# A change to a kernel

A Trainium2 kernel in raw Bass. Each change is traced through the code before it is run; then its result is given, and at the end why.

## The inputs

From the reference program:

~~~python
kernel_name = 'mk_conv_seq_d2_conv_nhwc256_87b617'
~~~

The reference program's inputs, by name, type and shape:

~~~text
x: float32 [4, 64, 64, 256]
L0_conv_norm_g: float32 [256]
L0_conv_norm_b: float32 [256]
L0_conv_in_proj_W: float32 [256, 768]
L0_conv_fwd_xproj_W: float32 [384, 64]
L0_conv_fwd_dt_W: float32 [48, 384]
L0_conv_fwd_dt_b: float32 [384]
L0_conv_fwd_A_log: float32 [384, 8]
L0_conv_fwd_D: float32 [384]
L0_conv_bwd_xproj_W: float32 [384, 64]
L0_conv_bwd_dt_W: float32 [48, 384]
L0_conv_bwd_dt_b: float32 [384]
L0_conv_bwd_A_log: float32 [384, 8]
L0_conv_bwd_D: float32 [384]
L0_conv_dw_kernel: float32 [3, 3, 1, 384]
L0_conv_pw_W: float32 [384, 384]
L0_conv_gate: float32 [384]
L0_conv_out_W: float32 [384, 256]
L0_conv_norm2_g: float32 [256]
L0_conv_norm2_b: float32 [256]
L0_conv_fuse_W1: float32 [256, 512]
L0_conv_fuse_b1: float32 [512]
L0_conv_fuse_W2: float32 [512, 256]
L0_conv_fuse_b2: float32 [256]
L1_conv_Wf: float32 [256, 32]
L1_conv_bf: float32 [32]
L1_conv_Wg: float32 [256, 32]
L1_conv_bg: float32 [32]
L1_conv_Wh: float32 [256, 256]
L1_conv_bh: float32 [256]
L1_conv_Wo: float32 [256, 256]
L1_conv_bo: float32 [256]
L1_conv_gamma: float32 [1]
~~~

## The kernel

This version passes the check below. Parts that the changes do not touch are left out, as marked.

~~~python
from contextlib import ExitStack
import concourse.bass as bass
from concourse import mybir
ALU = mybir.AluOpType
ACT = mybir.ActivationFunctionType
AX = mybir.AxisListType
F32 = mybir.dt.float32
F32R = mybir.dt.float32r
P = 128
B, H, W, C = 4, 64, 64, 256
INNER = 384
STATES = 8
RANK = 48
CK = C // 8
EPS = 1e-5
KB = C // P
CB = INNER // P
TOK = 512
TILES = B * H * W // TOK
PER_IMAGE = H * W // TOK
ROWS = TOK // W
T = 4
# ... lines 23 to 65 stand in the diff
    return tile - 1 if step in NEXT_JOBS else tile
def jobs_of(it):
    if exact(it) and it == -1:
# ... lines 69 to 72 left out
def front_job(tile, step):
    it = iteration_of(tile, step)
    return jobs_before(it) + jobs_of(it).index(step) + 1
# ... lines 76 to 79 left out
    at = jobs_of(it).index(step)
# ... lines 81 to 85 left out
    last = max(j for j in range(len(jobs)) if j % FRONT_BANKS == at)
    return jobs_before(it) - len(jobs) + last + 1, jobs[last]
def back_job(g, step):
    return len(BACK_JOBS) * g + BACK_JOBS.index(step) + 1
def emptied(g, step):
# ... lines 91 to 103 stand in the diff
    ctx = ExitStack()
    with ctx:
        def sb(name, shape, dt=F32):
            return ctx.enter_context(nc.sbuf_tensor(name, shape, dt))
        def sem(name):
            return ctx.enter_context(nc.semaphore(name))
        gamma_sb = keep["gamma"]
        ident, ones = keep["ident"], keep["ones"]
        in_w = [sb(f"in_w{i}", [P, KB, 2 * INNER], F32R) for i in range(2)]
        xproj_w = [sb(f"xproj_w{i}", [P, KB, P], F32R) for i in range(2)]
        dt_w = sb("dt_w", [P, INNER])
        pw_w = sb("pw_w", [P, CB, INNER])
        out_w = sb("out_w", [P, CB, C])
        w1 = sb("w1", [P, KB, 2 * C])
        w2 = sb("w2", [P, 2 * KB, C])
# ... lines 119 to 129 stand in the diff
        mix = sb("mix", [P, 4, CB])
        fg_bias = sb("fg_bias", [P, 1])
# ... lines 132 to 138 stand in the diff
        b2_bc = sb("b2_bc", [P, C])
        res_bc = keep["res_bc"]
        xf = sb("xf", [P, T + 1, C])
# ... lines 142 to 145 left out
        xnt = [sb(f"xnt{i}", [P, KB, 2, TOK // 2 + W], F32R) for i in range(2)]
        xp = sb("xp", [P, CB, ROWS + 2, W + 2])
        proj_sb = sb("proj_sb", [P, TOK])
# ... lines 149 to 182 stand in the diff
        stats1_ok = sem("stats1_ok")
        std1_ok = sem("std1_ok")
        front_full = sem("front_full")
# ... lines 186 to 198 stand in the diff
        stats2_ok = sem("stats2_ok")
        std2_ok = sem("std2_ok")
        bias2_ok = sem("bias2_ok")
        back_full = sem("back_full")
# ... lines 203 to 205 left out
        fg_ok = sem("fg_ok")
        v_high = sem("v_high")
        fg_stored = sem("fg_stored")
        v_stored = sem("v_stored")
# ... lines 210 to 221 left out
        def iterations(eng, body, after=2):
# ... lines 223 to 272 left out
        def _(pe):
            def turn(out, in_):
                return pe.transpose(out, in_, ident[:, :])
            def front(step, f, par):
# ... lines 277 to 330 left out
                elif kind == "pw":
                    if i == "0":
                        pe.wait_ge(front_out, front_job(f, "conv2"))
                    for cb in range(CB):
# ... lines 335 to 350 stand in the diff
                    return
                kind, i = step[:-1], int(step[-1])
                at = BACK_JOBS.index(step)
# ... lines 354 to 398 left out
                elif kind == "fg":
                    if i == 0:
                        pe.wait_ge(back_act, emptied(g, "x1t1")[1])
# ... lines 402 to 404 left out
                elif kind == "v":
                    for t in range(2):
                        for kb in range(KB):
                            t4 = 2 * i + t
# ... lines 409 to 435 stand in the diff
                        else:
                            front(step, tile, 1 - par if where == "next" else par)
            iterations(pe, body)
        @block.scalar
        def _(act):
            def front(step, f, par):
                if step == "ln1_std":
                    act.wait_ge(stats1_ok, 5 * f + 2)
                    nc.scalar.activation(std1[:, :, :], mv1[:, :, 1:2], ACT.Sqrt, bias=eps[:, :]).then_inc(std1_ok, 1)
# ... lines 445 to 449 left out
                act.wait_ge(front_full, front_job(f, job))
# ... lines 451 to 453 left out
                elif job == "xnth":
                    last = nc.scalar.activation(xnt[0][:, :, :, TOK // 2:], bank[:, 0:KB * P].rearrange(
                        "p (kb h n) -> p kb h n", kb=KB, h=2), ACT.Copy)
                elif job.startswith("inx"):
# ... lines 458 to 465 stand in the diff
                    last = nc.scalar.activation(xp[:, cb, dr * (ROWS + 1), 1:W + 1], bank[:, TOK // 2:TOK // 2 + W],
                                                ACT.Identity, scale=edge[:, bass.ds(2 * f + dr, 1)],
                                                bias=halo_bias[:, dr, cb:cb + 1])
                elif job == "proj":
                    last = nc.scalar.activation(proj_sb[:, :], bank[:, :], ACT.Identity, bias=proj_bias[:, :])
                elif job == "bct":
                    if not (exact(f) and f < 2):
                        act.wait_ge(state_ok, TILE_OPS * (f - 1))
                    src = bank[:, :].rearrange("p (t d r) -> p t d r", t=T, d=2)[:, :, :, RANK:RANK + 2 * STATES]
                    last = nc.scalar.activation(bc[:, par, :, :, :], src, ACT.Copy)
# ... lines 476 to 486 stand in the diff
                        act.wait_ge(back_dve, emptied(f - 1, f"yt{cb}")[1])
                    for dr in range(2):
                        src = xp[:, cb, 1 + dr:dr + ROWS:2, 1:W + 1].rearrange("p wr (wc dc) -> p dc wr wc", dc=2)
# ... lines 490 to 493 left out
                    last = nc.scalar.activation(q_sb[:, cb, :], bank[:, :], ACT.Silu,
                                                bias=in_bias[:, CB + cb:CB + cb + 1])
                elif job.startswith("pw"):
# ... lines 497 to 508 stand in the diff
                    act.wait_ge(stats2_ok, 5 * g + 2)
                    nc.scalar.activation(std2[:, :, :], mv2[:, :, 1:2], ACT.Sqrt, bias=eps[:, :]).then_inc(std2_ok, 1)
# ... lines 511 to 515 left out
                act.wait_ge(back_full, back_job(g, step))
                if step.startswith("h2t"):
                    nc.scalar.activation(xt[:, i, :], bank[:, :], ACT.Identity, scale=col[:, g2_c[i]:g2_c[i] + 1],
                                         bias=col[:, b2_c[i]:b2_c[i] + 1]).then_inc(back_act, 1)
                elif step.startswith("w1"):
                    nc.scalar.activation(hid[:, i, :], bank[:, :], ACT.Gelu,
                                         bias=col[:, fb1_c[i]:fb1_c[i] + 1]).then_inc(back_act, 1)
                elif step.startswith("x1t"):
                    nc.scalar.activation(xt[:, i, :], bank[:, :], ACT.Copy).then_inc(back_act, 1)
# ... lines 525 to 559 stand in the diff
                        else:
                            front(step, tile, 1 - par if where == "next" else par)
            iterations(act, body)
# ... lines 563 to 594 stand in the diff
            def norm_step(what, tile, x_in, out, n, stats, mv, std, shift, ok, std_ok):
                base = 5 * tile
                if what == "stats":
# ... lines 598 to 607 left out
                elif what == "shift":
                    dve.wait_ge(ok, base + 3)
                    last = nc.vector.scalar_tensor_tensor(shift[:, :, :], mv[:, :, 0:1], -1.0, std[:, :, :],
# ... lines 611 to 616 stand in the diff
                last.then_inc(ok, 1)
            def front(step, f, par):
                if step.startswith("ln1") and step != "ln1_std":
                    if step == "ln1_stats":
                        dve.wait_ge(x_loaded, 96 * (f + 1))
                        if not (exact(f) and f == 0):
                            dve.wait_ge(front_out, front_job(f - 1, "inx5"))
# ... lines 624 to 652 left out
            def back(step, g, par):
# ... lines 654 to 674 left out
                if step.startswith("yt"):
                    if i == 0:
                        dve.wait_ge(r_ok, CB * g + CB)
                    nc.vector.scalar_tensor_tensor(y_ch[:, i, :], bank[:, :], mix[:, 0, i:i + 1], r_sb[:, i, :],
                                                   ALU.mult, ALU.add).then_inc(y_half, 1)
                    dve.wait_ge(y_half, CB * g + i + 1)
                    nc.vector.tensor_tensor(y_ch[:, i, :], y_ch[:, i, :], q_sb[:, i, :],
                                            ALU.mult).then_inc(back_dve, 1)
                else:
                    half = xb[:, 2 * i:2 * i + 2, :].rearrange("p t c -> p (t c)")
                    if step == "out0":
                        dve.wait_ge(xb_loaded, 16 * T * (g + 1))
# ... lines 687 to 765 stand in the diff
                        due += late
                    for step, tile, where in sum(due, []):
                        if where == "back":
                            back(step, tile, 1 - par)
                        else:
                            front(step, tile, 1 - par if where == "next" else par)
            iterations(dve, body)
def prepare(nc, w, m):
    ctx = ExitStack()
    with ctx:
        def sem(name):
            return ctx.enter_context(nc.semaphore(name))
# ... lines 778 to 792 stand in the diff
        dve_ok = sem("dve_ok")
        pe_ok = sem("pe_ok")
        split_done, split_done_dve = sem("split_done"), sem("split_done_dve")
        def channels(v):
            return v.rearrange("(b p) -> p b", p=P)
        def rows(v):
            return v.rearrange("(b p) n -> p b n", p=P)
        loads = [
            (in_raw, rows(w["in_proj_W"])),
            (m["pw_w"][:, :, :], rows(w["pw_W"])), (m["out_w"][:, :, :], rows(w["out_W"])),
            (m["w1"][:, :, :], rows(w["fuse_W1"])), (m["w2"][:, :, :], rows(w["fuse_W2"])),
            (xproj_raw[:, :, 0:64], rows(w["fwd_xproj_W"])), (xproj_raw[:, :, 64:128], rows(w["bwd_xproj_W"])),
            (m["dt_w"][0:RANK, :], w["fwd_dt_W"]), (m["dt_w"][64:64 + RANK, :], w["bwd_dt_W"]),
# ... lines 806 to 809 left out
        for i, (weight, bias) in enumerate((("Wf", "bf"), ("Wg", "bg"))):
            loads.append((m["fg_w"][:, :, i * CK:(i + 1) * CK], rows(w[weight])))
# ... lines 812 to 823 stand in the diff
        n_loads = len(loads) + len(vectors)
        with nc.Block() as block:
            @block.sync
            def _(sp):
                for dst, src in loads:
# ... lines 829 to 839 stand in the diff
                pool.wait_ge(built, 2)
                nc.gpsimd.affine_select(out=ident[:, :], in_=ident[:, :], compare_op=ALU.not_equal, fill=1.0,
                                        base=0, pattern=[[-1, P]], channel_multiplier=1).then_inc(built, 1)
                nc.gpsimd.memset(m["edge"][:, 0:2 * TILES:2 * PER_IMAGE], 0.0)
                nc.gpsimd.memset(m["edge"][:, 2 * PER_IMAGE - 1:2 * TILES:2 * PER_IMAGE], 0.0).then_inc(built, 1)
            @block.scalar
            def _(act):
# ... lines 847 to 854 stand in the diff
                pe.wait_ge(loaded, 16 * n_loads)
                for jb in range(KB):
                    for cb in range(KB):
                        mm = pe.transpose(ps[0][:, (jb * KB + cb) * P:(jb * KB + cb + 1) * P],
                                          wh[:, cb, jb * P:(jb + 1) * P], ident[:, :])
                mm.then_inc(pe_ok, 1)
# ... lines 861 to 887 left out
                mm.then_inc(pe_ok, 1)
            @block.vector
# ... lines 890 to 902 stand in the diff
                for jb in range(KB):
# ... lines 904 to 907 left out
                nc.vector.tensor_copy(m["in_bias"][:, :], psB[0][:, 0:2 * CB])
                nc.vector.tensor_copy(in_gt[:, 0:2, :], psD[0][:, :].rearrange("p (cb n) -> p cb n", cb=2))
                nc.vector.tensor_copy(in_gt[:, 2, :], psD[1][:, 0:KB * P]).then_inc(split_done, 1)
                dve.wait_ge(pe_ok, 4)
# ... lines 912 to 918 stand in the diff
                    for tap in range(9):
# ... lines 920 to 926 stand in the diff
                dve.wait_ge(dve_ok, 2)
                nc.vector.tensor_tensor(mix[:, 2, :], mix[:, 3, :], mix[:, 0, :], ALU.mult)
                dve.wait_ge(pe_ok, 2)
                nc.vector.tensor_copy(m["value_w"][:, :, :].rearrange("p b c -> p (b c)"), ps[1][:, :])
                nc.vector.tensor_tensor(bo_bc, bo_bc, ps[2][:, 0:C], ALU.add).then_inc(dve_ok, 1)
                dve.wait_ge(dve_ok, 3)
                nc.vector.tensor_scalar(m["res_bc"][:, :], bo_bc, m["gamma_sb"][:, 0:1], None,
                                        ALU.mult).then_inc(dve_ok, 1)
# ... lines 935 to 943 left out
    ctx = ExitStack()
    with ctx:
        def sb(name, shape, dt=F32):
            return ctx.enter_context(nc.sbuf_tensor(name, shape, dt))
        def ps(name):
            return ctx.enter_context(nc.psum_tensor(name, [P, 512], F32))
        def sem(name):
            return ctx.enter_context(nc.semaphore(name))
        ident, ones, gamma_sb = keep["ident"], keep["ones"], keep["gamma"]
# ... lines 953 to 980 left out
        exp_ok = sem("exp_ok")
# ... lines 982 to 1199 left out
def build(nc, x, w, out):
# ... lines 1201 to 1204 left out
    with ExitStack() as ctx:
        keep = {
            "ident": ctx.enter_context(nc.sbuf_tensor("ident", [P, P], F32)),
            "ones": ctx.enter_context(nc.sbuf_tensor("ones", [P, P], F32)),
            "gamma": ctx.enter_context(nc.sbuf_tensor("gamma_sb", [P, 1], F32)),
            "res_bc": ctx.enter_context(nc.sbuf_tensor("res_bc", [P, C], F32)),
# ... lines 1211 to 1233 left out
~~~

## The check

Each version is built for the chip and then run in the instruction-level simulator with its race detector on. The run must end, and the outputs must be finite and agree with the reference within bounds. A version can fail by a data race, a semaphore race, a deadlock, NaN or inf, wrong values, a read of memory that it has not written, or a refusal by the build. The simulator fills memory that was never written with NaN and refuses most reads of bytes that still belong to an earlier tile.

## Change 1, to the kernel above

~~~diff
--- before.py
+++ after.py
@@ -23,43 +23,61 @@
 SPLIT = 3 * CK
 TICKS = 48
 OWN = {
-    0: ["dtb0"], 1: ["dtb1"], 2: ["dtb2"], 5: ["z0"], 6: ["z1"], 8: ["z2", "conv0a"], 10: ["conv0b"],
-    11: ["conv0c"], 12: ["utb0"], 13: ["conv1a"], 14: ["utb1"], 15: ["conv1b"], 16: ["utb2"], 17: ["conv1c"],
-    18: ["utb3"], 19: ["conv2a"], 20: ["conv2b"], 21: ["conv2c"], 27: ["pw0"], 29: ["pw1"], 30: ["pw2"],
+    5: ["dtb0"], 6: ["z0", "dtb1"], 7: ["z1", "dtb2"], 8: ["z2", "dtb3", "conv0a"], 10: ["conv0b"],
+    11: ["conv0c", "umb0", "umb1"], 13: ["conv1a"], 14: ["umb2", "umb3"], 15: ["conv1b"], 17: ["conv1c"],
+    19: ["conv2a"], 20: ["conv2b"], 21: ["conv2c"], 27: ["pw0"], 28: ["pw1"], 29: ["pw2"],
 }
 NEXT = {
     10: ["ln1_stats"], 11: ["ln1_mean"], 14: ["ln1_std"], 15: ["ln1_rstd"], 16: ["ln1_shift"],
-    17: ["ln1_norm"], 21: ["xnt0"], 22: ["xnt1"], 23: ["xnth"], 26: ["proj"], 28: ["bct"],
-    29: ["gd_mul", "inx0"], 31: ["inx1", "gd_sum"], 32: ["inx2"], 33: ["inx3"], 34: ["inx4"], 35: ["inx5"],
-    36: ["dtf0"], 37: ["dtf1"], 38: ["dtf2"], 42: ["utf0"], 43: ["utf1"], 44: ["utf2"], 45: ["utf3"],
+    17: ["ln1_norm"], 21: ["xnt0"], 22: ["xnt1"], 23: ["xnth"], 25: ["proj"], 27: ["bct"],
+    28: ["gd_mul"], 30: ["inx0", "inx1", "gd_sum"], 31: ["inx2", "inx3"], 32: ["xk0", "inx4"], 33: ["inx5", "xk1"],
+    34: ["dtf0"], 35: ["dtf1", "xk2"], 36: ["dtf2"], 37: ["dtf3"],
+    42: ["umf0", "umf1"], 45: ["umf2", "umf3"],
 }
 BACK = {
     2: ["yt0"], 4: ["yt1"], 6: ["yt2"], 9: ["out0"], 10: ["out1"], 11: ["ln2_stats"], 12: ["ln2_mean"],
     14: ["ln2_std"], 15: ["ln2_rstd"], 16: ["ln2_shift"], 17: ["ln2_norm"], 21: ["h2t0"], 22: ["h2t1"],
-    24: ["w10"], 25: ["w11"], 26: ["w12"], 28: ["w13"], 32: ["w20"], 34: ["w21"], 38: ["x1t0"], 39: ["x1t1"],
+    26: ["w10"], 27: ["w11"], 28: ["w12"], 29: ["w13"], 32: ["w20"], 34: ["w21"], 38: ["x1t0"], 39: ["x1t1"],
     43: ["fg0"], 44: ["v0"], 46: ["v1"],
 }
-DECAYS_AT = [3, 9, 14, 20, 26, 32, 39, 43]
+CHAINS = 2 * STATES
+SLOT = TICKS // CHAINS
+EXP_AT = {1: 1, 4: 2, 5: 3, 9: 4, 12: 5, 16: 6, 18: 7, 21: 8, 24: 9, 26: 10, 31: 11, 33: 12, 38: 13, 40: 14, 43: 15}
+EXP_FIRST = 46
+RING = 4
 def steps_in_order(*tables):
     return [s for tick in range(TICKS) for table in tables for s in table.get(tick, [])]
-NOT_PSUM = ("ln1", "ln2", "gd")
+NOT_PSUM = ("ln1", "ln2", "gd", "um")
 def psum_jobs(*tables):
     return [s.removesuffix("c") for s in steps_in_order(*tables)
             if not s.startswith(NOT_PSUM) and not (s.startswith("conv") and s[-1] in "ab")]
 NEXT_JOBS, OWN_JOBS, FRONT_JOBS = psum_jobs(NEXT), psum_jobs(OWN), psum_jobs(OWN, NEXT)
 BACK_JOBS = psum_jobs(BACK)
 LAG = 1
-FRONT_BANKS, BACK_BANKS, DECAY_BANKS = 3, 2, 3
+FRONT_BANKS, BACK_BANKS, STATE_BANKS = 3, 2, 3
 BY_DVE = ("yt", "out", "w2", "v")
 SPLIT_JOBS = 3
-PAIR_OPS = [["p1a"], ["p1b", "s1a"], ["s1b", "p2a", "y1a"], ["p2b", "s2a", "y1b"], ["p3a", "s2b", "y2a"],
-            ["p3b", "y3a", "y2b", "y3b"]]
-PAIR_LIST = [op for tick in PAIR_OPS for op in tick]
-PAIRS = STATES // 2
-FIRST_OPS = 2
-DIR_OPS = PAIRS * len(PAIR_LIST) + FIRST_OPS
-TILE_OPS = 2 * DIR_OPS
-FILLS = 6
+FIRST_HALF = ["p1", "s1", "y1", "p2"]
+SECOND_HALF = ["s2", "y2", "p3", "y3"]
+def slot_ops(q):
+    ops = []
+    for i in range(4):
+        ops.append((q, FIRST_HALF[i]))
+        if q == 0 and i < 2:
+            ops.append((0, f"e{i}"))
+        if q > 0:
+            ops.append((q - 1, SECOND_HALF[i]))
+    if q == STATES + 1:
+        ops += [(1, "e0"), (1, "e1")]
+    if q == CHAINS - 1:
+        ops += [(q, op) for op in SECOND_HALF]
+    return ops
+TILE_LIST = [op for q in range(CHAINS) for op in slot_ops(q)]
+TILE_OPS = len(TILE_LIST)
+def part_of_slot(q, j):
+    ops = slot_ops(q)
+    cut = [len(ops) * i // SLOT for i in range(SLOT + 1)]
+    return ops[cut[j]:cut[j + 1]]
 def exact(k):
     return isinstance(k, int)
 def iteration_of(tile, step):
@@ -91,13 +109,12 @@
     dve = step.startswith(BY_DVE)
     same = [s for s in BACK_JOBS if s.startswith(BY_DVE) == dve]
     return dve, len(same) * g + same.index(step) + 1
-def state_op(k, d, pair, op):
-    at = PAIR_LIST.index(op) + 1
-    if pair > 0:
-        at += FIRST_OPS
-    else:
-        at += (PAIR_LIST.index(op) >= 1) + (PAIR_LIST.index(op) >= 3)
-    return TILE_OPS * k + DIR_OPS * d + pair * len(PAIR_LIST) + at
+def state_op(k, q, op):
+    return TILE_OPS * k + TILE_LIST.index((q, op)) + 1
+def chain_done(k, q, op):
+    return state_op(k, q, op) if q >= 0 else state_op(k - 1, q + CHAINS, op)
+def multiplied(f, d, t):
+    return 2 * T * f + T * d + t + 1
 def token_of(d, j):
     return j if d == 0 else T - 1 - j
 def layer0(nc, keep, x, w, f_d, g_d, v_d, xres_d):
@@ -119,11 +136,10 @@
         fg_w = sb("fg_w", [P, KB, 2 * CK])
         value_w = sb("value_w", [P, KB, C])
         conv_w = sb("conv_w", [P, CB, 9, P])
-        n_cols = 4 * KB + 5 * CB + 4 + KB
+        n_cols = 4 * KB + 3 * CB + 4 + KB
         col = sb("col", [P, n_cols])
         at = iter(range(n_cols))
         g1_c, b1_c, g2_c, b2_c = ([next(at) for _ in range(KB)] for _ in range(4))
-        dtb_c = [[next(at) for _ in range(CB)] for _ in range(2)]
         df_c, db_c, gate_c = ([next(at) for _ in range(CB)] for _ in range(3))
         fb1_c = [next(at) for _ in range(4)]
         bh_c = [next(at) for _ in range(KB)]
@@ -132,7 +148,9 @@
         in_bias = sb("in_bias", [P, 2 * CB])
         proj_bias = sb("proj_bias", [P, 1])
         halo_bias = sb("halo_bias", [P, 2, CB])
-        decay = sb("decay", [P, CB, 2, STATES])
+        rates = sb("rates", [P, 2, STATES, INNER])
+        dtb_row = sb("dtb_row", [2, 2, INNER], F32R)
+        two = sb("two", [2, P], F32R)
         taps = sb("taps", [P, CB, 9])
         eps = sb("eps", [P, 1])
         edge = sb("edge", [P, 2 * TILES])
@@ -149,34 +167,38 @@
         bc = sb("bc", [P, 2, T, 2, 2 * STATES])
         bcm = sb("bcm", [P, 2, 2, 2, STATES])
         direct = sb("direct", [P, 2, 2, 2, 1])
-        dt = sb("dt", [P, 2, CB, TOK])
-        ut = sb("ut", [P, CB, TOK])
+        dt = sb("dt", [P, 2, T, INNER])
+        x_win = sb("x_win", [P, T, INNER])
         u = sb("u", [P, 2, T, INNER])
         gel = sb("gel", [P, 2, TOK])
         q_sb = sb("q_sb", [P, CB, TOK])
         r_sb = sb("r_sb", [P, CB, TOK])
-        dec = sb("dec", [P, 2, 2, CB, 3, P])
-        p_st = sb("p_st", [P, 2, INNER])
-        s_st = sb("s_st", [P, 2, INNER])
+        dec = sb("dec", [P, RING, T - 1, INNER])
         y_tok = sb("y_tok", [P, 2, T, INNER])
         y_ch = sb("y_ch", [P, CB, TOK])
         conv_sb = y_ch
+        x_ch = y_ch
         xb = sb("xb", [P, T, C])
         stats2 = sb("stats2", [P, T, 6])
         mv2 = sb("mv2", [P, T, 2])
         std2 = sb("std2", [P, T, 1])
         shift2 = sb("shift2", [P, T, 1])
-        h2 = sb("h2", [P, T, C])
         xt = sb("xt", [P, KB, TOK])
         hid = sb("hid", [P, 2 * KB, TOK])
-        fg_raw = sb("fg_raw", [P, TOK])
+        h2 = hid[:, 0:2, :].rearrange("p i (t c) -> p (i t) c", t=2)
+        v_st = hid[:, :, :].bitcast(F32R).rearrange("p (i t) c -> p i t c", i=2)
+        fg_raw = gel[:, 0, :]
         fg_hi = sb("fg_hi", [P, TOK], F32R)
         fg_lo = sb("fg_lo", [P, TOK], F32R)
-        v_st = sb("v_st", [P, 2, 2, 2 * C], F32R)
         psF = [ctx.enter_context(nc.psum_tensor(f"psF{i}", [P, 512], F32)) for i in range(FRONT_BANKS)]
         psB = [ctx.enter_context(nc.psum_tensor(f"psB{i}", [P, 512], F32)) for i in range(BACK_BANKS)]
-        psD = [ctx.enter_context(nc.psum_tensor(f"psD{i}", [P, 512], F32)) for i in range(DECAY_BANKS)]
+        psS = ctx.enter_context(nc.psum_tensor("psS", [P, STATE_BANKS, 512], F32))
+        rates_loaded = sem("rates_loaded")
         prepare(nc, w, locals())
+        def blocks(a):
+            return a.rearrange("p (a b) -> p a b", a=STATE_BANKS)
+        def state(q):
+            return blocks(psS[:, q % RING, 0:INNER]) if q % RING < 3 else psS[:, :, INNER:512]
         x_tok = x.rearrange("b (j wr dr) (wc dc) c -> (b j) dr dc wr wc c", wr=ROWS // 2, dr=2, dc=2)
         x_row = x.rearrange("b h w c -> (b h) w c")
         x_loaded = sem("x_loaded")
@@ -186,13 +208,14 @@
         front_out = sem("front_out")
         split_ok = sem("split_ok")
         halo_ok = sem("halo_ok")
+        rates_ok = sem("rates_ok")
         u_mul = sem("u_mul")
+        arg_ok = sem("arg_ok")
         direct_ok = sem("direct_ok")
         skip_ok = sem("skip_ok")
         gel_ok = sem("gel_ok")
         r_ok = sem("r_ok")
-        dec_ok = sem("dec_ok")
-        dec_full = sem("dec_full")
+        exp_ok = sem("exp_ok")
         state_ok = sem("state_ok")
         y_half = sem("y_half")
         xb_loaded = sem("xb_loaded")
@@ -335,16 +358,15 @@
                         mm = pe.matmul(bank[:, :], pw_w[:, cb, int(i) * P:int(i) * P + P], conv_sb[:, cb, :],
                                        start=cb == 0, stop=cb == CB - 1)
                 elif step.startswith("dt"):
-                    d, cb = "fb".index(step[2]), int(step[3])
+                    d, t = "fb".index(step[2]), int(step[3])
                     r0 = 64 * d
-                    mm = pe.matmul(bank[:, :], dt_w[r0:r0 + RANK, cb * P:(cb + 1) * P],
-                                   proj_sb[r0:r0 + RANK, :], start=True, stop=True)
-                elif step.startswith("ut"):
-                    d, t = "fb".index(step[2]), int(step[3])
-                    if t == 0:
-                        pe.wait_ge(u_mul, 6 * f + 3 * (d + 1))
-                    for cb in range(CB):
-                        mm = turn(bank[:, cb * P:(cb + 1) * P], ut[:, cb, t * P:(t + 1) * P])
+                    pe.matmul(bank[:, 0:INNER], proj_sb[r0:r0 + RANK, t * P:(t + 1) * P],
+                              dt_w[r0:r0 + RANK, :], start=True, stop=False)
+                    mm = pe.matmul(bank[:, 0:INNER], two[:, :], dtb_row[:, d, :], start=False, stop=True)
+                elif kind == "xk":
+                    pe.wait_ge(front_out, front_job(f, f"inx{2 * int(i) + 1}"))
+                    for t in range(T):
+                        mm = turn(bank[:, t * P:(t + 1) * P], x_ch[:, int(i), t * P:(t + 1) * P])
                 mm.then_inc(front_full, 1)
             def back(step, g, par):
                 if step.startswith(NOT_PSUM):
@@ -409,27 +431,8 @@
                             mm = pe.matmul(bank[:, t * C:(t + 1) * C], xt[:, kb, t4 * P:(t4 + 1) * P],
                                            value_w[:, kb, :], start=kb == 0, stop=kb == KB - 1)
                 mm.then_inc(back_full, 1)
-            def turn_decays(k, par, pair8, j):
-                d, pair, n = pair8 // PAIRS, pair8 % PAIRS, j % 2
-                step = j // 2
-                q = 2 * PAIRS * k + pair8
-                pe.wait_ge(dec_ok, 2 * CB * q + CB * (n + 1))
-                ops = ["p1a", "p1b", "p2a", "p2b", "p3a", "p3b"]
-                if j >= DECAY_BANKS:
-                    pe.wait_ge(state_ok, state_op(k, d, pair, ops[j - DECAY_BANKS]))
-                elif pair8 > 0:
-                    b8 = pair8 - 1
-                    pe.wait_ge(state_ok, state_op(k, b8 // PAIRS, b8 % PAIRS, ops[j - DECAY_BANKS]))
-                elif not (exact(k) and k == 0):
-                    pe.wait_ge(state_ok, state_op(k - 1, 1, PAIRS - 1, ops[j - DECAY_BANKS]))
-                slot = step if d == 0 else 2 - step
-                for cb in range(CB):
-                    mm = turn(psD[j % DECAY_BANKS][:, cb * P:(cb + 1) * P], dec[:, pair8 % 2, n, cb, slot, :])
-                mm.then_inc(dec_full, 1)
             def body(k, par, part):
                 for tick, todo in ticks(k, part):
-                    if part not in ("front", "back"):
-                        turn_decays(k, par, tick // 6, tick % 6)
                     for step, tile, where in todo:
                         if where == "back":
                             back(step, tile, 1 - par)
@@ -458,8 +461,8 @@
                     cb, dr = int(job[-1]) // 2, int(job[-1]) % 2
                     if job == "inx0":
                         act.wait_ge(halo_ok, f + 1)
-                        if not (exact(f) and f == 0):
-                            act.wait_ge(u_mul, 6 * f)
+                    nc.scalar.activation(x_ch[:, cb, dr * 256:(dr + 1) * 256], bank[:, 0:TOK // 2], ACT.Identity,
+                                         bias=in_bias[:, cb:cb + 1])
                     dst = xp[:, cb, 1 + dr:dr + ROWS:2, 1:W + 1].rearrange("p wr (wc dc) -> p dc wr wc", dc=2)
                     nc.scalar.activation(dst, bank[:, 0:TOK // 2].rearrange(
                         "p (dc wr wc) -> p dc wr wc", dc=2, wr=ROWS // 2), ACT.Identity, bias=in_bias[:, cb:cb + 1])
@@ -476,11 +479,11 @@
                 elif job.startswith("conv"):
                     last = nc.scalar.activation(conv_sb[:, int(job[-1]), :], bank[:, :], ACT.Copy)
                 elif job.startswith("dt"):
-                    d, cb = "fb".index(job[2]), int(job[3])
-                    if not (exact(f) and f == 0):
-                        act.wait_ge(u_mul, 6 * (f - 1) + 3 * (d + 1))
-                    last = nc.scalar.activation(dt[:, d, cb, :], bank[:, :], ACT.Silu,
-                                                bias=col[:, dtb_c[d][cb]:dtb_c[d][cb] + 1])
+                    d, t = "fb".index(job[2]), int(job[3])
+                    if t == 0 and not (exact(f) and f == 0):
+                        act.wait_ge(u_mul, multiplied(f - 1, d, T - 1))
+                        act.wait_ge(arg_ok, CHAINS * (f - 1) + STATES * (d + 1))
+                    last = nc.scalar.activation(dt[:, d, t, :], bank[:, 0:INNER], ACT.Silu)
                 elif job.startswith("z"):
                     cb = int(job[-1])
                     if not (exact(f) and f == 0):
@@ -497,12 +500,15 @@
                     cb = int(job[-1])
                     if not (exact(f) and f == 0 and cb < 2):
                         act.wait_ge(r_ok, CB * f + cb - 1)
+                    if cb == 0 and not (exact(f) and f < 2):
+                        act.wait_ge(fg_ok, f - 1)
                     last = nc.scalar.activation(gel[:, cb % 2, :], bank[:, :], ACT.Gelu)
-                elif job.startswith("ut"):
-                    d, t = "fb".index(job[2]), int(job[3])
-                    if t == 0 and not (exact(f) and f == 0):
-                        act.wait_ge(state_ok, TILE_OPS * (f - 1) + DIR_OPS * (d + 1))
-                    last = nc.scalar.activation(u[:, d, t, :], bank[:, 0:INNER], ACT.Copy)
+                elif job.startswith("xk"):
+                    if job == "xk0" and not (exact(f) and f == 0):
+                        act.wait_ge(u_mul, multiplied(f - 1, 1, T - 1))
+                    i = int(job[-1])
+                    last = nc.scalar.activation(x_win[:, :, i * P:(i + 1) * P],
+                                                bank[:, :].rearrange("p (t c) -> p t c", t=T), ACT.Copy)
                 last.then_inc(front_out, 1)
             def back(step, g, par):
                 if step == "ln2_std":
@@ -525,35 +531,34 @@
                 elif step == "fg0":
                     if not (exact(g) and g == 0):
                         act.wait_ge(fg_stored, 96 * g)
+                    act.wait_ge(r_ok, CB * TILES if exact(g) and g == TILES - 1 else CB * (g + 2))
                     nc.scalar.activation(fg_raw[0:2 * CK, :], bank[0:2 * CK, :], ACT.Identity,
                                          bias=fg_bias[0:2 * CK, :]).then_inc(back_act, 1)
                     act.wait_ge(back_act, emptied(g, step)[1])
                     nc.scalar.activation(fg_hi[0:2 * CK, :], fg_raw[0:2 * CK, :], ACT.Copy).then_inc(fg_high, 1)
                 elif step.startswith("v"):
-                    if i == 0 and not (exact(g) and g == 0):
-                        act.wait_ge(v_stored, 32 * g)
                     nc.scalar.activation(v_st[:, i, :, 0:C], bank[:, :].rearrange("p (t c) -> p t c", t=2),
                                          ACT.Copy).then_inc(v_high, 1)
-            def decays(k, pair8):
-                q = 2 * PAIRS * k + pair8
-                d, pair = pair8 // PAIRS % 2, pair8 % PAIRS
-                f = k + pair8 // (2 * PAIRS)
-                act.wait_ge(front_out, front_job(f, f"dt{'fb'[d]}2"))
-                if not (exact(k) and 2 * PAIRS * k + pair8 < 2):
-                    act.wait_ge(dec_full, FILLS * (q - 1))
-                first = 1 - d
-                for n in range(2):
-                    for cb in range(CB):
-                        nc.scalar.activation(dec[:, pair8 % 2, n, cb, :, :],
-                                             dt[:, d, cb, first * P:(first + 3) * P].rearrange("p (t w) -> p t w", t=3),
-                                             ACT.Exp, scale=decay[:, cb, d, 2 * pair + n:2 * pair + n + 1]
-                                             ).then_inc(dec_ok, 1)
+            def turn_rates():
+                for d, raw in enumerate((y_tok, u)):
+                    act.wait_ge(rates_loaded, 16 * (d + 1))
+                    src = raw[:, :, :, :].rearrange("p a t c -> p (a t c)").rearrange("p (c n) -> p n c", n=STATES)
+                    nc.scalar.activation(rates[:, d, :, :], src, ACT.Exp).then_inc(rates_ok, 1)
+            def decays(k, q):
+                act.wait_ge(arg_ok, CHAINS * k + q + 1)
+                if not (exact(k) and k == 0 and q < RING):
+                    act.wait_ge(state_ok, chain_done(k, q - RING, "y3"))
+                nc.scalar.activation(state(q), blocks(dec[:, q % RING, 0, :]), ACT.Exp, scale=-1.0).then_inc(exp_ok, 1)
+                nc.scalar.activation(dec[:, q % RING, 1:, :], dec[:, q % RING, 1:, :], ACT.Exp,
+                                     scale=-1.0).then_inc(exp_ok, 1)
             def body(k, par, part):
                 for tick, todo in ticks(k, part):
-                    if tick in DECAYS_AT and part != "back":
-                        slot = DECAYS_AT.index(tick)
-                        if slot == 2 * PAIRS - 1 if part == "front" else part != "tail" or slot < 2 * PAIRS - 1:
-                            decays(k, slot + 1)
+                    if exact(k) and k == -1 and tick == 30:
+                        turn_rates()
+                    if tick in EXP_AT and part not in ("front", "back"):
+                        decays(k, EXP_AT[tick])
+                    if tick == EXP_FIRST and part not in ("tail", "back"):
+                        decays(k + 1, 0)
                     for step, tile, where in todo:
                         if where == "back":
                             back(step, tile, 1 - par)
@@ -563,32 +568,39 @@
         @block.gpsimd
         def _(pool):
             def multiply(f, step):
-                d, cb = "fb".index(step[2]), int(step[3])
-                pool.wait_ge(front_out, front_job(f, step))
-                if d == 1:
-                    pool.wait_ge(front_full, front_job(f, "utf3"))
-                elif not (exact(f) and f == 0):
-                    pool.wait_ge(front_full, front_job(f - 1, "utb3"))
-                if d == 0 and cb == 0:
-                    pool.wait_ge(front_out, front_job(f, "inx5"))
-                for dr in range(2):
-                    src = xp[:, cb, 1 + dr:dr + ROWS:2, 1:W + 1].rearrange("p wr (wc dc) -> p dc wr wc", dc=2)
-                    half = slice(dr * 256, (dr + 1) * 256)
-                    last = nc.gpsimd.tensor_tensor(
-                        ut[:, cb, half].rearrange("p (dc wr wc) -> p dc wr wc", dc=2, wr=ROWS // 2),
-                        dt[:, d, cb, half].rearrange("p (dc wr wc) -> p dc wr wc", dc=2, wr=ROWS // 2),
-                        src, ALU.mult)
-                last.then_inc(u_mul, 1)
+                d, t = "fb".index(step[2]), int(step[3])
+                pool.wait_ge(front_out, front_job(f, "dtf3" if d == 0 else "dtb3"))
+                if t == 0 and not (exact(f) and f == 0):
+                    pool.wait_ge(state_ok, state_op(f - 1, STATES * (d + 1) - 1, "y3"))
+                    if d == 1:
+                        pool.wait_ge(state_ok, TILE_OPS * f)
+                nc.gpsimd.tensor_tensor(u[:, d, t, :], dt[:, d, t, :], x_win[:, t, :], ALU.mult).then_inc(u_mul, 1)
+            def exponents(k, q):
+                d, n = q // STATES, q % STATES
+                pool.wait_ge(front_out, front_job(k, f"dt{'fb'[d]}3"))
+                if not (exact(k) and k == 0 and q < RING):
+                    pool.wait_ge(state_ok, chain_done(k, q - RING, "p3"))
+                for j in range(1, T):
+                    last = nc.gpsimd.tensor_tensor(dec[:, q % RING, j - 1, :], dt[:, d, token_of(d, j), :],
+                                                   rates[:, d, n, :], ALU.mult)
+                last.then_inc(arg_ok, 1)
             def body(k, par, part):
                 for tick, todo in ticks(k, part):
                     for step, tile, where in todo:
-                        if step.startswith("dt"):
+                        if step.startswith("um"):
                             multiply(tile, step)
                         elif step == "ln2_norm":
                             pool.wait_ge(stats2_ok, 5 * tile + 5)
                             for t in range(T):
                                 last = nc.gpsimd.tensor_tensor(xb[:, t, :], xb[:, t, :], b2_bc[:, :], ALU.add)
                             last.then_inc(bias2_ok, 1)
+                    if tick % SLOT == 0:
+                        q = tick // SLOT + 2
+                        if q < CHAINS and part not in ("front", "back"):
+                            exponents(k, q)
+                        elif q >= CHAINS and part not in ("tail", "back"):
+                            exponents(k + 1, q - CHAINS)
+            pool.wait_ge(rates_ok, 2)
             iterations(pool, body)
         @block.vector
         def _(dve):
@@ -611,6 +623,8 @@
                                                           ALU.mult, ALU.mult)
                 elif what == "norm":
                     dve.wait_ge(ok, base + 4)
+                    if out is h2 and not (exact(tile) and tile == 0):
+                        dve.wait_ge(v_stored, 32 * tile)
                     for i in range(n):
                         last = nc.vector.tensor_scalar(out[:, i, :], x_in[:, i, :], std[:, i, :], shift[:, i, :],
                                                        ALU.mult, ALU.add)
@@ -687,79 +701,72 @@
                     elif step == "w20":
                         dve.wait_ge(bias2_ok, g + 1)
                     nc.vector.tensor_tensor(half, bank[:, :], half, ALU.add).then_inc(back_dve, 1)
-            def states(k, par, pair8, j):
-                d, pair = pair8 // PAIRS, pair8 % PAIRS
-                def scalar(step, n, what):
-                    at = 2 * pair + n + (STATES if what == "c" else 0)
-                    return bc[:, par, token_of(d, step), d, at:at + 1]
-                def done(op):
-                    dve.wait_ge(state_ok, state_op(k, d, pair, op))
-                def y_before(op):
-                    if op[2] == "b":
-                        done(op[:2] + "a")
-                    elif pair > 0:
-                        dve.wait_ge(state_ok, state_op(k, d, pair - 1, op[:2] + "b"))
-                    elif d == 1:
-                        dve.wait_ge(state_ok, state_op(k, 0, PAIRS - 1, "y3b"))
-                def direct_term(j2):
-                    t = token_of(d, 3 * j2)
-                    coef = direct[:, par, t // 3, d, :]
+            def states(k, par, slot, j):
+                def scalar(q, t, what):
+                    at = q % STATES + (STATES if what == "c" else 0)
+                    return bc[:, par, t, q // STATES, at:at + 1]
+                def done(q, op):
+                    dve.wait_ge(state_ok, state_op(k, q, op))
+                def y_before(q, step):
+                    if q % STATES > 0:
+                        done(q - 1, f"y{step}")
+                    elif step == T - 1:
+                        done(q // STATES, "e1")
+                    elif q > 0:
+                        done(q - 1, f"y{T - 1 - step}")
+                def own_term(d, at):
+                    t = token_of(d, (T - 1) * at)
+                    coef = direct[:, par, t // (T - 1), d, :]
+                    dve.wait_ge(u_mul, multiplied(k, d, T - 1))
                     if d == 0:
                         nc.vector.tensor_scalar(y_tok[:, par, t, :], u[:, d, t, :], coef, None,
                                                 ALU.mult).then_inc(state_ok, 1)
                     else:
+                        done(STATES - 1, "y3") if at == 0 else done(0, "e0")
                         nc.vector.scalar_tensor_tensor(y_tok[:, par, t, :], u[:, d, t, :], coef, y_tok[:, par, t, :],
                                                        ALU.mult, ALU.add).then_inc(state_ok, 1)
-                for op in PAIR_OPS[j]:
-                    step, n = int(op[1]), "ab".index(op[2])
-                    p_t, s_t = p_st[:, n, :], s_st[:, n, :]
-                    if op[0] == "p":
-                        fill = FILLS * (2 * PAIRS * k + pair8) + j + 1
-                        if pair == 0 and op == "p1a":
-                            dve.wait_ge(front_out, front_job(k, f"ut{'fb'[d]}3"))
-                            if d == 0:
-                                dve.wait_ge(direct_ok, 2 * k + 2)
-                                if not (exact(k) and k < 2):
-                                    dve.wait_ge(back_full, back_job(k - 2, "yt2"))
-                        if step > 1:
-                            done(f"s{step - 1}{op[2]}")
-                        elif pair8 > 0:
-                            b8 = pair8 - 1
-                            dve.wait_ge(state_ok, state_op(k, b8 // PAIRS, b8 % PAIRS, f"y3{op[2]}"))
-                        elif not (exact(k) and k == 0):
-                            dve.wait_ge(state_ok, state_op(k - 1, 1, PAIRS - 1, f"y3{op[2]}"))
-                        dve.wait_ge(dec_full, fill)
-                        dec_ps = psD[j % DECAY_BANKS][:, 0:INNER]
-                        if step == 1:
-                            nc.vector.scalar_tensor_tensor(p_t, u[:, d, token_of(d, 0), :], scalar(0, n, "b"), dec_ps,
-                                                           ALU.mult, ALU.mult).then_inc(state_ok, 1)
-                        else:
-                            nc.vector.tensor_tensor(p_t, s_t, dec_ps, ALU.mult).then_inc(state_ok, 1)
-                    elif op[0] == "s":
-                        done(f"p{step}{op[2]}" if step == 1 else f"y1{op[2]}")
-                        nc.vector.scalar_tensor_tensor(s_t, u[:, d, token_of(d, step), :], scalar(step, n, "b"), p_t,
+                for q, op in part_of_slot(slot, j):
+                    kind, step = op[0], int(op[1])
+                    if kind == "e":
+                        own_term(q, step)
+                        continue
+                    d, s_t = q // STATES, state(q)
+                    t = token_of(d, step)
+                    if op == "p1":
+                        if q == 0:
+                            dve.wait_ge(direct_ok, 2 * k + 2)
+                            if not (exact(k) and k < 2):
+                                dve.wait_ge(back_full, back_job(k - 2, "yt2"))
+                        if q % STATES == 0:
+                            dve.wait_ge(u_mul, multiplied(k, d, T - 1))
+                        dve.wait_ge(exp_ok, 2 * (CHAINS * k + q) + 1)
+                        t0 = token_of(d, 0)
+                        nc.vector.scalar_tensor_tensor(s_t, blocks(u[:, d, t0, :]), scalar(q, t0, "b"), s_t,
+                                                       ALU.mult, ALU.mult).then_inc(state_ok, 1)
+                    elif kind == "p":
+                        done(q, f"y{step - 1}")
+                        if step == 2:
+                            dve.wait_ge(exp_ok, 2 * (CHAINS * k + q) + 2)
+                        nc.vector.tensor_tensor(s_t, s_t, blocks(dec[:, q % RING, step - 1, :]),
+                                                ALU.mult).then_inc(state_ok, 1)
+                    elif kind == "s":
+                        done(q, f"p{step}")
+                        nc.vector.scalar_tensor_tensor(s_t, blocks(u[:, d, t, :]), scalar(q, t, "b"), s_t,
                                                        ALU.mult, ALU.add).then_inc(state_ok, 1)
                     else:
-                        y_t = y_tok[:, par, token_of(d, step), :]
-                        src = s_t if step < 3 else p_t
-                        done(f"s{step}{op[2]}" if step < 3 else f"p3{op[2]}")
-                        if op[2] == "a" and pair == 0 and d == 0 and step < 3:
-                            nc.vector.tensor_scalar(y_t, src, scalar(step, n, "c"), None, ALU.mult).then_inc(state_ok, 1)
+                        y_t = blocks(y_tok[:, par, t, :])
+                        done(q, f"s{step}" if step < T - 1 else f"p{step}")
+                        if q == 0 and step < T - 1:
+                            nc.vector.tensor_scalar(y_t, s_t, scalar(q, t, "c"), None, ALU.mult).then_inc(state_ok, 1)
                         else:
-                            y_before(op)
-                            nc.vector.scalar_tensor_tensor(y_t, src, scalar(step, n, "c"), y_t,
+                            y_before(q, step)
+                            nc.vector.scalar_tensor_tensor(y_t, s_t, scalar(q, t, "c"), y_t,
                                                            ALU.mult, ALU.add).then_inc(state_ok, 1)
-                    if pair == 0 and op == "p1a":
-                        if d == 1:
-                            dve.wait_ge(state_ok, state_op(k, 0, PAIRS - 1, "y3b"))
-                        direct_term(0)
-                    if pair == 0 and op == "s1a":
-                        direct_term(1)
             def body(k, par, part):
                 late = []
                 for tick, todo in ticks(k, part):
                     if part not in ("front", "back"):
-                        states(k, par, tick // 6, tick % 6)
+                        states(k, par, tick // SLOT, tick % SLOT)
                     late.append(todo)
                     due = [late.pop(0)] if len(late) > LAG else []
                     if tick == TICKS - 1:
@@ -778,15 +785,15 @@
         wh, wo, wh_t = (m["hid"][:, i, :].rearrange("p (b c) -> p b c", b=KB) for i in range(3))
         bh_rep = m["hid"][:, 3, 0:KB * P].rearrange("p (b c) -> p b c", b=KB)
         bo_bc = m["hid"][:, 3, KB * P:KB * P + C]
-        a_log = m["y_ch"][:, 0, 0:CB * 2 * STATES].rearrange("p (cb d n) -> p cb d n", cb=CB, d=2)
         in_raw = m["r_sb"][:, :, :].rearrange("p cb n -> p (cb n)").rearrange("p (kb n) -> p kb n", kb=KB)
         in_g = m["q_sb"][:, :, :].rearrange("p cb n -> p (cb n)").rearrange("p (kb n) -> p kb n", kb=KB)
-        in_gt = m["ut"][:, :, 0:KB * P]
+        in_gt = m["x_win"][:, 0:CB, 0:KB * P]
         xproj_raw = m["xt"][:, 0, 0:CB * P].rearrange("p (cb n) -> p cb n", cb=CB)
         xproj_g = m["xt"][:, 1, 0:KB * P].rearrange("p (kb n) -> p kb n", kb=KB)
         col, mix = m["col"], m["mix"]
+        dtb_raw = m["gel"][0:2, :, 0:INNER]
         ident, ones = m["ident"], m["ones"]
-        ps, psB, psD = m["psF"], m["psB"], m["psD"]
+        ps, psB, psD = m["psF"], m["psB"], [m["psS"][:, i, :] for i in range(STATE_BANKS)]
         loaded = sem("loaded")
         built = sem("built")
         act_ok = sem("act_ok")
@@ -812,12 +819,12 @@
             loads.append((m["fg_bias"][i * CK:(i + 1) * CK, 0:1], w[bias].rearrange("(p o) -> p o", o=1)))
         vectors = []
         for c, v in ((m["g1_c"], w["norm_g"]), (m["b1_c"], w["norm_b"]), (m["g2_c"], w["norm2_g"]),
-                     (m["b2_c"], w["norm2_b"]), (m["dtb_c"][0], w["fwd_dt_b"]), (m["dtb_c"][1], w["bwd_dt_b"]),
+                     (m["b2_c"], w["norm2_b"]),
                      (m["df_c"], w["fwd_D"]), (m["db_c"], w["bwd_D"]), (m["gate_c"], w["gate"]),
                      (m["fb1_c"], w["fuse_b1"]), (m["bh_c"], w["bh"])):
             vectors.append((col[:, c[0]:c[-1] + 1], channels(v)))
-        for d, v in enumerate((w["fwd_A_log"], w["bwd_A_log"])):
-            loads.append((a_log[:, :, d, :], rows(v)))
+        for d, v in enumerate((w["fwd_dt_b"], w["bwd_dt_b"])):
+            loads.append((dtb_raw[:, d, :], v.partition_broadcast(2)))
         dw = w["dw_kernel"].rearrange("kh kw o (cb p) -> cb p (kh kw o)", p=P)
         for cb in range(CB):
             vectors.append((m["taps"][:, cb, :], dw[cb]))
@@ -829,11 +836,15 @@
                     sp.dma_start(dst, src).then_inc(loaded, 16)
                 for dst, src in vectors:
                     sp.dma_start(dst, src, allow_slow_non_contiguous=True).then_inc(loaded, 16)
+                for raw, v in ((m["y_tok"], w["fwd_A_log"]), (m["u"], w["bwd_A_log"])):
+                    sp.dma_start(raw[:, :, :, :].rearrange("p a t c -> p (a t c)"),
+                                 v.rearrange("c n -> (c n)").partition_broadcast(P)).then_inc(m["rates_loaded"], 16)
                 sp.wait_ge(loaded, 16 * n_loads)
             @block.gpsimd
             def _(pool):
                 nc.gpsimd.memset(ident[:, :], 0.0).then_inc(built, 1)
                 nc.gpsimd.memset(ones[:, :], 1.0)
+                nc.gpsimd.memset(m["two"][:, :].bitcast(F32), 1.0)
                 nc.gpsimd.memset(m["eps"][:, :], EPS)
                 nc.gpsimd.memset(m["edge"][:, :], 1.0)
                 nc.gpsimd.memset(m["xp"][:, :, :, :], 0.0).then_inc(built, 1)
@@ -847,8 +858,7 @@
                 act.wait_ge(loaded, 16 * n_loads)
                 g0, g1 = m["gate_c"][0], m["gate_c"][-1] + 1
                 nc.scalar.activation(mix[:, 0, :], col[:, g0:g1], ACT.Sigmoid)
-                nc.scalar.activation(mix[:, 1, :], col[:, g0:g1], ACT.Sigmoid, scale=-1.0)
-                nc.scalar.activation(a_log[:, :, :, :], a_log[:, :, :, :], ACT.Exp).then_inc(act_ok, 1)
+                nc.scalar.activation(mix[:, 1, :], col[:, g0:g1], ACT.Sigmoid, scale=-1.0).then_inc(act_ok, 1)
             @block.tensor
             def _(pe):
                 pe.wait_ge(built, 4)
@@ -890,13 +900,23 @@
             def _(dve):
                 dve.wait_ge(loaded, 16 * n_loads)
                 dve.wait_ge(built, 4)
+                nc.vector.tensor_copy(m["dtb_row"][:, :, :], dtb_raw[:, :, :]).then_inc(split_done_dve, 1)
+                dve.wait_ge(split_done_dve, 1)
+                nc.vector.tensor_tensor(dtb_raw[:, :, :], dtb_raw[:, :, :], m["dtb_row"][:, :, :].bitcast(F32),
+                                        ALU.subtract).then_inc(split_done_dve, 1)
+                dve.wait_ge(split_done_dve, 2)
+                nc.vector.tensor_scalar(dtb_raw[:, :, :], dtb_raw[:, :, :], ident[0:2, 1:2], None,
+                                        ALU.mult).then_inc(split_done_dve, 1)
+                dve.wait_ge(split_done_dve, 3)
+                nc.vector.scalar_tensor_tensor(m["dtb_row"][:, :, :], m["dtb_row"][:, :, :].bitcast(F32), ident[0:2, 0:1],
+                                               dtb_raw[:, :, :], ALU.mult, ALU.add)
                 for kb in range(KB):
                     c = m["g1_c"][kb]
                     last = nc.vector.tensor_scalar(in_g[:, kb, :], in_raw[:, kb, :], col[:, c:c + 1], None, ALU.mult)
                 last.then_inc(split_done, 1)
                 dve.wait_ge(split_done, 1)
                 nc.vector.tensor_copy(m["in_w"][0][:, :, :], in_g).then_inc(split_done_dve, 1)
-                dve.wait_ge(split_done_dve, 1)
+                dve.wait_ge(split_done_dve, 4)
                 nc.vector.tensor_tensor(m["in_w"][1][:, :, :], in_g, m["in_w"][0][:, :, :].bitcast(F32), ALU.subtract)
                 dve.wait_ge(pe_ok, 1)
                 nc.vector.tensor_copy(wh_t[:, :, :].rearrange("p b c -> p (b c)"), ps[0][:, :])
@@ -912,7 +932,7 @@
                 nc.vector.tensor_copy(m["proj_bias"][:, :], psD[2][:, 0:1])
                 xproj_ps = psB[1][:, 0:KB * P].rearrange("p (kb n) -> p kb n", kb=KB)
                 nc.vector.tensor_copy(m["xproj_w"][0][:, :, :], xproj_ps).then_inc(split_done_dve, 1)
-                dve.wait_ge(split_done_dve, 2)
+                dve.wait_ge(split_done_dve, 5)
                 nc.vector.tensor_tensor(m["xproj_w"][1][:, :, :], xproj_ps, m["xproj_w"][0][:, :, :].bitcast(F32),
                                         ALU.subtract)
                 for cb in range(CB):
@@ -920,7 +940,6 @@
                         nc.vector.tensor_scalar(m["conv_w"][:, cb, tap, :], ident[:, :],
                                                 m["taps"][:, cb, tap:tap + 1], None, ALU.mult)
                 dve.wait_ge(act_ok, 1)
-                nc.vector.tensor_scalar(m["decay"][:, :, :, :], a_log[:, :, :, :], -1.0, None, ALU.mult)
                 nc.vector.tensor_scalar(mix[:, 0, :], mix[:, 0, :], 0.5, None, ALU.mult)
                 f0, b0 = m["df_c"][0], m["db_c"][0]
                 nc.vector.tensor_tensor(mix[:, 3, :], col[:, f0:f0 + CB], col[:, b0:b0 + CB], ALU.add).then_inc(dve_ok, 1)
~~~

### Trace

1. Hunks, in diff order.
   - Schedule tables: new `um`, `xk` and per-token `dt` steps, `EXP_AT`, `slot_ops`, `TILE_LIST`.
   - Helpers: `state_op`, `chain_done`, `multiplied`.
   - SBUF: `rates`, `dtb_row`, `two`, `x_win` and the reshaped `dt`, `dec` are added. `p_st`, `s_st`, `ut`, `decay` go. `h2` and `v_st` alias `hid`, `fg_raw` aliases `gel`, `x_ch` aliases `y_ch`.
   - PSUM: `psS` of three banks, viewed through `state(q)`.
   - Semaphores: `rates_ok`, `arg_ok`, `exp_ok`, `rates_loaded` replace `dec_ok` and `dec_full`.
   - PE: `dt` with a bias matmul, `xk` transposes, no `turn_decays`.
   - ACT: `x_ch`, `dt`, `xk`, `fg0`, `v`, `turn_rates`, `decays`.
   - Pool: `multiply`, `exponents`.
   - DVE: `h2` wait on `v_stored`, `states` rewritten.
   - `prepare`: `dtb_row` hi/lo split, rates DMA, shifted `split_done_dve` counts.

2. Space. Additions in bytes per partition: `rates` 2·8·384·4 = 24576, `dtb_row` 3072, `two` 512. Removals: `p_st` and `s_st` 6144, `h2` 4096, `fg_raw` 2048, `v_st` 8192, `decay` 192, six `col` columns 24. Net is +7464. Summing the printed tensors gives about 211400, against about 208 KiB. The four omitted lines after `xf` evidently include small statistics, so the total is not exact, but nothing printed exceeds the limit. PSUM is 3 + 2 + 3 = 8 banks.

3. Bias split in `prepare`. `dtb_row` becomes hi, `dtb_raw` becomes raw minus hi, then is scaled by `ident[0:2, 1:2]`, that is (0, 1). The last op adds hi times `ident[0:2, 0:1]`, that is (1, 0). Row 0 holds hi and row 1 holds lo. Three increments precede the `in_w` copy, so its wait at 4 and the `xproj_w` wait at 5 agree.

4. Rates. The DMA fills `y_tok` and `u` with 3072 floats each, which is 384·8. `turn_rates` waits 16 and 32 on one queue's DMAs sharing one semaphore. Could 16 be met by the second DMA's increments? The Trainium skill's DMA page warns that two in-flight DMAs sharing a semaphore can pass an intermediate wait early. The two issue together without a wait between them, so `rates_loaded >= 16` is suspect in principle. ACT reaches it at tick 30 of iteration -1, after long work, and the `loaded` waits use totals. This stays a possible fault, not a certain one.

5. Aliases. Could `h2` be overwritten while `v_st` is being stored? `dve.wait_ge(v_stored, 32 * tile)` closes it. `w1` writes to `hid` follow `h2t` through `back_full`, so they are behind the same wait. `fg_raw` on `gel[:, 0, :]`: `fg0` waits `CB * (g + 2)` on `r_ok`, and `pw0` waits `fg_ok, f - 1`. Both directions are closed. `x_ch` on `y_ch`: `inx0` at tick 30 waits for a PE job issued after `pw2` at 29, and the skill states that matmuls complete in order.

6. Pool rings. `exponents` rewrites `dec[q % 4]` after `chain_done(k, q - 4, "p3")`, the last reader of that slot. ACT's read of part 0 precedes p1 through `exp_ok`. `dt` is rewritten after `u_mul` and `arg_ok` cover its readers. `u[0]` is rewritten after chain 7's y3, `u[1]` after `TILE_OPS * f`. These close.

7. PSUM sharing. `state(3)` takes columns 384:512 of all three banks. At tick 5 ACT writes it while DVE may work on `state(1)` or `state(0)`; `chain_done` orders only chain q - 4 against q. Bytes are disjoint, but the skill's PSUM page says two engines in one bank and quadrant collide regardless of address. This is a possible bank conflict depending on timing.

8. DVE order within a tile. Run `slot_ops`. Slot 0 gives (0,p1), (0,e0), (0,s1), (0,e1), (0,y1), (0,p2), six ops. Each of slots 1 to 8 gives 8 ops: first half of q interleaved with second half of q - 1. So slots 0 to 8 hold 6 + 64 = 70 ops.

9. Slot 9: `if q == STATES + 1: ops += [(1, "e0"), (1, "e1")]` appends after the loop. The loop gives (9,p1) 71, (8,s2) 72, (9,s1) 73, (8,y2) 74, (9,y1) 75, (8,p3) 76, (9,p2) 77, (8,y3) 78. Then (1,e0) is 79 and (1,e1) is 80.

10. Does (8,y3) need (1,e1)? For q = 8, step 3, the branch `if q == 0 and step < T - 1` is false, so `y_before(8, 3)` runs. There `q % STATES` is 0, so the first arm is skipped; `elif step == T - 1: done(q // STATES, "e1")` is taken, with `q // STATES` = 1. `done` waits `state_ok >= state_op(k, 1, "e1")`, which is 80 in tile 0.

11. Can `state_ok` reach 80 without op 80? Each op increments once, and only DVE increments it in the printed code. At op 78 at most 77 increments exist. Ops 79 and 80 sit behind this wait in the same engine's program, so the wait is never met. The key (1, "e1") occurs once in `TILE_LIST`, so `index` cannot return an earlier place. By contrast q = 0's y3, in slot 1, waits (0,e1), op 4, which is earlier. The e0 wait `done(STATES - 1, "y3")` refers to slot 8 and would be satisfied.

12. Does the cut of `part_of_slot` alter the order? It only slices the 10 ops of slot 9 as 0:3, 3:6, 6:10; y3 at position 7 still comes before e0 and e1 in the third part. DVE therefore stops at tick 29 of tile 0, and ACT and Pool then stall on `state_ok`, and PE on `front_out`.

13. Weighing: the rates semaphore and the shared PSUM banks are possible faults met earlier, but both depend on timing or on how the checker treats banks. The self-wait of (8,y3) holds on every schedule. The forecast is a hang in the first tile.

Verdict before the run: it deadlocks (chance of passing: 4 in 100).

### Result

The version failed with a data race.

~~~text
PsumBankConflict: PSUM bank conflict (core 0): Activation WRITE(psS) and the earlier DVE READ(psS) both use PSUM bank 5, partitions 0-31, and nothing orders them: the earlier instruction is DVE instruction #88 and engine Activation is only synchronized with DVE instructions through #72.
Prior Instruction I-5035 : DVE TensorScalarPtr wait:S[state_ok]>=4 out=[dt.float32@y_tok_set+1152:[[3072, 128], [1, 384]]] in=[dt.float32@psS_set:[[1536, 128], [1, 384]], dt.float32@bc_set+104:[[256, 128], [1, 1]], dt.float32@y_tok_set+1152:[[3072, 128], [1, 384]]] op0=AluOpType.mult reverse0=False op1=AluOpType.add reverse1=False apply_transpose=False is_tensor_scalar_addr=False is_scalar_tensor_tensor=True is_tensor_tensor_scan=False negate_second_output=False  update:S[state_ok]++1
Current Instruction I-2747 : ACT Activation wait:S[arg_ok]>=4 out=[dt.float32@psS_set+384:[[1536, 128], [512, 3], [1, 128]]] in=[dt.float32@dec_set+3456:[[4608, 128], [1, 384]], 0, -1, 0] func=ActivationFunctionType.Exp  update:S[exp_ok]++1
~~~

## Trying a fix

Step 7 found it: Activation I-2747 (`arg_ok>=4`, chain 3) writes `psS+384` across three banks, unordered with DVE #88, chain 0's y3 reading `psS+0` in bank 5. One bank per live chain is needed. Steps 9 to 11's self-wait and step 4's early `rates_loaded` wait are mended too.

~~~diff
--- before.py
+++ after.py
@@ -61,5 +61,5 @@
 SECOND_HALF = ["s2", "y2", "p3", "y3"]
 def slot_ops(q):
-    ops = []
+    ops = [(1, "e0"), (1, "e1")] if q == STATES + 1 else []
     for i in range(4):
         ops.append((q, FIRST_HALF[i]))
@@ -68,6 +68,4 @@
         if q > 0:
             ops.append((q - 1, SECOND_HALF[i]))
-    if q == STATES + 1:
-        ops += [(1, "e0"), (1, "e1")]
     if q == CHAINS - 1:
         ops += [(q, op) for op in SECOND_HALF]
@@ -198,6 +196,8 @@
         def blocks(a):
             return a.rearrange("p (a b) -> p a b", a=STATE_BANKS)
+        def bank_of(q):
+            return 1 if q % CHAINS == CHAINS - 1 else q % CHAINS % STATE_BANKS
         def state(q):
-            return blocks(psS[:, q % RING, 0:INNER]) if q % RING < 3 else psS[:, :, INNER:512]
+            return blocks(psS[:, bank_of(q), 0:INNER])
         x_tok = x.rearrange("b (j wr dr) (wc dc) c -> (b j) dr dc wr wc c", wr=ROWS // 2, dr=2, dc=2)
         x_row = x.rearrange("b h w c -> (b h) w c")
@@ -542,11 +542,12 @@
             def turn_rates():
                 for d, raw in enumerate((y_tok, u)):
-                    act.wait_ge(rates_loaded, 16 * (d + 1))
+                    act.wait_ge(rates_loaded, 32)
                     src = raw[:, :, :, :].rearrange("p a t c -> p (a t c)").rearrange("p (c n) -> p n c", n=STATES)
                     nc.scalar.activation(rates[:, d, :, :], src, ACT.Exp).then_inc(rates_ok, 1)
             def decays(k, q):
                 act.wait_ge(arg_ok, CHAINS * k + q + 1)
-                if not (exact(k) and k == 0 and q < RING):
-                    act.wait_ge(state_ok, chain_done(k, q - RING, "y3"))
+                before = max(c for c in range(q - RING, q) if bank_of(c) == bank_of(q))
+                if before >= 0 or not (exact(k) and k == 0):
+                    act.wait_ge(state_ok, chain_done(k, before, "y3"))
                 nc.scalar.activation(state(q), blocks(dec[:, q % RING, 0, :]), ACT.Exp, scale=-1.0).then_inc(exp_ok, 1)
                 nc.scalar.activation(dec[:, q % RING, 1:, :], dec[:, q % RING, 1:, :], ACT.Exp,
~~~

Each chain now owns one bank, and ACT refills it after the last y3 there. Chain 15 takes bank 1, so chains 14, 15 and the next tile's 0 and 1 never clash with a live neighbour. The shorter ring adds waits: chain 3 at tick 5 needs slot 1, chain 15 at tick 43 needs slot 14; neither depends on later ACT work. The e pair now precedes (8,y3). Left-out lines may still hide another fault. Chance of passing: 77 in 100.

The patched version passed the check.

The run bears out the missing order between ACT and DVE, and the end of it shows DVE getting past slot 9. The patch cures both faults; it was not run on a chip. A bank per live chain is one way to do it: what is needed is an order wherever two engines share a bank and quadrant, as the new waits give when a bank is refilled. It gives up the fourth PSUM slot, so the exponential of chain 1 now waits for y3 of chain 15, not 13, of the tile before. The `rates_loaded` hunk is not proven: the failing run had passed `turn_rates` without objection.

## Why change 1 failed

The rule that decides is in the message and in the Trainium skill's PSUM page: two engines on one bank and quadrant need an order even at disjoint columns. Before the change ACT left the decay banks alone: PE filled each one after a `state_ok` wait for its last reader, and DVE waited on `dec_full`.

The second fault has its own rule: an engine's wait is never met when the count can be reached only through increments that stand later in its own program. (8,y3) did so; the e pair of direction 1 now stands first in slot 9, as the pair of direction 0 stands before (0,y3).

On a chip, an overlap in time raises `PSUM_COLLISION` and can corrupt data; harm depends on overlap, which is not run.

The trace in hindsight. Step 7 found the place but called the conflict "possible", "depending on timing", and step 13 ranked it below the self-wait. What was assumed is that the checker needs an overlap in time; it needs only a missing order. Step 7 is right that `chain_done` orders only chain q - 4 against q. It did not carry this through at q = 3: chain -1 belongs to the tile before, so this wait never covers chain 0 of the same tile, and in tile 0 the guard `if not (exact(k) and k == 0 and q < RING)` skips it altogether. The message confirms that no other wait orders the two, and the read lies in slot 1, before slot 9.

The self-wait of steps 10 and 11 recounts correctly: (8,y3) is op 78 and waits for op 80. The first run did not reach it, because the conflict stopped the simulator. In the patched version the pair takes places 71 and 72 and (8,y3) place 80, so its wait looks back.

Step 4's doubt holds as a rule, since the increments of two DMAs in flight are not ordered across engines. The patched version waits for 32 before both reads.

To carry over. Where two engines touch the same PSUM bank and quadrant, look for an order between them, direct or through a third engine, first trips with skipped waits included. A view that crosses several banks needs this for each bank that it touches. Disjoint columns are not enough, and a missing order suffices for this checker.
